# A change to a kernel

A Trainium2 kernel in raw Bass. Each change is traced through the code before it is run; then its result is given, and at the end why.

## The inputs

From the reference program:

~~~python
kernel_name = 'mk_cond_resid_d2_seqx_r4_4a8c89'
_drawn_inputs = setup_inputs
def setup_inputs(seed: int=0):
    np.random.seed(seed)
    _w = jnp.asarray
    def _rec_inputs():
        import jax
        import jax.numpy as jnp
        _rk = jax.random.key(seed)
        x = -7.109e-05 + 0.9999 * jax.random.normal(jax.random.fold_in(_rk, 1), (128, 64, 512), jnp.float32)
        _lenS = 64 - jax.random.randint(jax.random.fold_in(_rk, 7), (128,), 0, max(1, 64 // 4) + 1, jnp.int32)
        _lenS2 = 64 - jax.random.randint(jax.random.fold_in(_rk, 8), (128,), 0, max(1, 64 // 4) + 1, jnp.int32)
        itok_B_0_7 = jax.random.randint(jax.random.fold_in(_rk, 11), (128,), 0, 8, jnp.int32)
        itok_B_1_198 = jax.random.randint(jax.random.fold_in(_rk, 12), (128,), 1, 199, jnp.int32)
        return (x, itok_B_0_7, itok_B_1_198)
    x, itok_B_0_7, itok_B_1_198 = _rec_inputs()
    def _L0_cond_setup():
        import jax, jax.numpy as jnp
        import numpy as np
        B, C, D, T, N_SUBJECTS = (128, 64, 64, 512, 8)
        key = jax.random.key(seed)
        kx, ks, kw = jax.random.split(key, 3)
        x = jax.random.normal(kx, (B, C, T), dtype=jnp.float32)
        subjects = jax.random.randint(ks, (B,), 0, N_SUBJECTS, dtype=jnp.int64)
        weights = jax.random.normal(kw, (N_SUBJECTS, C, D), dtype=jnp.float32) * (1.0 / C ** 0.5)
        return {'x': x, 'subjects': subjects, 'weights': weights}
    _L0_cond_all = _L0_cond_setup()
    _L0_cond_in = {k: v for k, v in _L0_cond_all.items() if k in ('weights',)}
    del _L0_cond_all
    def _L1_cond_setup():
        import jax, jax.numpy as jnp
        import numpy as np
        B, C, T = (128, 64, 512)
        S, D = (200, 64)
        key = jax.random.key(seed)
        k1, k2, k3 = jax.random.split(key, 3)
        x = jax.random.normal(k1, (B, C, T), dtype=jnp.float32)
        conditions = jax.random.randint(k2, (B,), 0, S, dtype=jnp.int64)
        weights = jax.random.normal(k3, (S, C, D), dtype=jnp.float32) / jnp.sqrt(jnp.float32(C))
        return {'x': x, 'conditions': conditions, 'weights': weights}
    _L1_cond_all = _L1_cond_setup()
    _L1_cond_in = {k: v for k, v in _L1_cond_all.items() if k in ('weights',)}
    del _L1_cond_all
    return {'x': x, 'itok_B_0_7': itok_B_0_7, 'itok_B_1_198': itok_B_1_198, 'L0_cond_weights': _L0_cond_in['weights'], 'L1_cond_weights': _L1_cond_in['weights']}
def setup_inputs(seed=0):
    import zlib
    import numpy as np
    out = dict(_drawn_inputs(seed))
    spreads = {}
    factors = {}
    for name, (base, spread) in spreads.items():
        noise = np.random.default_rng([zlib.crc32(name.encode()), seed]).standard_normal(out[name].shape)
        drawn = base * np.exp(spread * noise) if base else spread * noise
        out[name] = jnp.asarray(drawn.astype(out[name].dtype))
    for name, factor in factors.items():
        out[name] = (out[name] * factor).astype(out[name].dtype)
    return out
~~~

## The kernel

This version passes the check below.

~~~python
import concourse.bass as bass
from concourse import mybir
from contextlib import ExitStack
def kernel_body(
    nc: bass.Bass,
    x_dram: bass.AP,
    subject_dram: bass.AP,
    cond_dram: bass.AP,
    w0_dram: bass.AP,
    w1_dram: bass.AP,
    out_dram: bass.AP,
):
    fp32 = mybir.dt.float32
    i32 = mybir.dt.int32
    ALU = mybir.AluOpType
    B, C, T = x_dram.shape
    S0 = w0_dram.shape[0]
    P = 2 * C
    J = 2
    Q = C // J
    PAIRS = B // 2
    SLOT = 4
    SLOTS = B // SLOT
    GROUP = 4
    GROUPS = SLOTS // GROUP
    GPAIRS = 2 * GROUP
    CHUNK = 2
    CHUNKS = SLOTS // CHUNK
    assert CHUNK == 2
    BANK = 512
    assert B == P and T == BANK and GPAIRS * C == BANK
    ROWS = S0 * C // P
    D_RING = 4
    M_RING = 2
    M_BANK = 6
    Y_BANKS = 6
    TURN = 8
    TURNS = C // TURN
    W1_RING = 3
    POOL = mybir.EngineType.Pool
    HALVES = [slice(0, C), slice(C, P)]
    x_view = x_dram.rearrange("(s b) (p j) t -> (b p) s (j t)", b=SLOT, j=J)
    out_view = out_dram.rearrange("(p h) c t -> (h c) p t", h=2)
    ctx = ExitStack()
    with ctx:
        def sb(name, shape, dt):
            return ctx.enter_context(nc.sbuf_tensor(name, shape, dt))
        def sem(name):
            return ctx.enter_context(nc.semaphore(name))
        xy = sb("xy", [P, SLOTS, J * T], fp32)
        w0_rows = sb("w0_rows", [P, ROWS, C], fp32)
        w0t = sb("w0t", [P, S0 * C], fp32)
        w1_rows = sb("w1_rows", [B, C, C], fp32)
        w1 = sb("w1", [P, PAIRS, C], fp32)
        w0t_diag = sb("w0t_diag", [P, D_RING, GPAIRS, P], fp32)
        m = sb("m", [P, M_RING, GROUP, J, C], fp32)
        ident = sb("ident", [P, P], fp32)
        cond = sb("cond", [B, 1], i32)
        subjects = sb("subjects", [1, B], i32)
        psum = ctx.enter_context(nc.psum_tensor("psum", [P, 8, BANK], fp32))
        w0_psum = psum[0:C, 7, :]
        s_cond = sem("s_cond")
        s_subjects = sem("s_subjects")
        s_w0_rows = sem("s_w0_rows")
        s_gather = sem("s_gather")
        s_gather_sent = sem("s_gather_sent")
        s_zeros = sem("s_zeros")
        s_ident = sem("s_ident")
        s_d_clear = sem("s_d_clear")
        s_w0_turned = sem("s_w0_turned")
        s_w0t = sem("s_w0t")
        s_w1_plus = sem("s_w1_plus")
        s_w1_turned = sem("s_w1_turned")
        s_w1_v = sem("s_w1_v")
        s_w1_s = sem("s_w1_s")
        s_w0_diag = sem("s_w0_diag")
        s_m_psum = sem("s_m_psum")
        s_m_v = sem("s_m_v")
        s_m_s = sem("s_m_s")
        s_y_psum = sem("s_y_psum")
        s_y_v = sem("s_y_v")
        s_y_s = sem("s_y_s")
        s_x = [sem(f"s_x{n}") for n in range(CHUNKS)]
        s_out = [sem(f"s_out{n}") for n in range(CHUNKS)]
        block = ctx.enter_context(nc.Block())
        @block.sync
        def _(sp):
            sp.dma_start(cond[:, :], cond_dram.rearrange("(b o) -> b o", o=1)).then_inc(s_cond, 16)
            for n in range(CHUNKS):
                slots = slice(n * CHUNK, (n + 1) * CHUNK)
                sp.dma_start(xy[:, slots, :], x_view[:, slots, :]).then_inc(s_x[n], 16)
            for n in range(CHUNKS):
                sp.wait_ge(s_y_v, SLOT * (n + 1))
                sp.wait_ge(s_y_s, SLOT * (n + 1))
                pairs = slice(n * 2 * CHUNK, (n + 1) * 2 * CHUNK)
                sp.dma_start(out_view[:, pairs, :],
                             xy[:, n * CHUNK:(n + 1) * CHUNK, :].rearrange("q s (h t) -> q (s h) t", h=2)
                             ).then_inc(s_out[n], 16)
            for n in range(CHUNKS):
                sp.wait_ge(s_out[n], 16)
        @block.gpsimd
        def _(pool):
            nc.gpsimd.memset(ident[:, :], 0.0).then_inc(s_zeros, 1)
            pool.wait_ge(s_zeros, 1)
            nc.gpsimd.affine_select(out=ident[:, :], in_=ident[:, :], compare_op=ALU.not_equal, fill=1.0,
                                    base=0, pattern=[[-1, P]], channel_multiplier=1).then_inc(s_ident, 1)
            pool.wait_ge(s_cond, 16)
            nc.gpsimd.indirect_dma_start(
                out=w1_rows[:, :, :].rearrange("b d e -> b (d e)"), out_offset=None,
                in_=w1_dram.rearrange("s d e -> s (d e)"),
                in_offset=bass.IndirectOffsetOnAxis(ap=cond[:, 0:1], axis=0),
                engine_sem=s_gather_sent).then_inc(s_gather, 16)
            pool.wait_ge(s_ident, 1)
            pool.wait_ge(s_gather, 16)
            pool.wait_ge(s_subjects, 16)
            pool.wait_ge(s_d_clear, 2)
            pool.wait_ge(s_w0t, 4)
            for g in range(GROUPS):
                if g >= D_RING:
                    pool.wait_ge(s_m_psum, g - D_RING + 1)
                first = g * 2 * GPAIRS
                _, picked = nc.values_load_multi_w_load_instructions(
                    subjects[0:1, first:first + 2 * GPAIRS], engines=(POOL,), min_val=0, max_val=S0 - 1,
                    skip_runtime_bounds_check_because="subjects index the 8 matrices")
                for n in range(2 * GPAIRS):
                    h, rows = n % 2, HALVES[n % 2]
                    nc.gpsimd.tensor_copy(w0t_diag[rows, g % D_RING, n // 2, h * C:(h + 1) * C],
                                          w0t[rows, bass.ds(picked[n] * C, C)]).then_inc(s_w0_diag, 1)
        @block.tensor
        def _(pe):
            pe.wait_ge(s_ident, 1)
            pe.wait_ge(s_w0_rows, 16)
            for z in range(ROWS):
                last = nc.tensor.transpose(w0_psum[:, z * P:(z + 1) * P], w0_rows[:, z, :], ident[:, :])
            last.then_inc(s_w0_turned, 1)
            pe.wait_ge(s_w1_plus, 1)
            for n in range(TURNS):
                if n >= W1_RING:
                    before = n - W1_RING
                    pe.wait_ge((s_w1_v, s_w1_s)[before % 2], before // 2 + 1)
                for z in range(TURN):
                    bank = 2 * (n % W1_RING) + z // 4
                    last = nc.tensor.transpose(psum[0:C, bank, (z % 4) * B:(z % 4 + 1) * B],
                                               w1_rows[:, :, n * TURN + z], ident[:, :])
                last.then_inc(s_w1_turned, 1)
            def products(g):
                pe.wait_ge(s_w0_diag, 2 * GPAIRS * (g + 1))
                if g >= M_RING:
                    pe.wait_ge(s_m_v, 4 * (g - M_RING + 1))
                    pe.wait_ge(s_m_s, 4 * (g - M_RING + 1))
                for k in range(GPAIRS):
                    last = nc.tensor.matmul(psum[:, M_BANK + g % M_RING, k * C:(k + 1) * C],
                                            w0t_diag[:, g % D_RING, k, :], w1[:, g * GPAIRS + k, :],
                                            start=True, stop=True)
                last.then_inc(s_m_psum, 1)
            def apply(g):
                pe.wait_ge(s_m_v, 4 * (g + 1))
                pe.wait_ge(s_m_s, 4 * (g + 1))
                for v in range(g * GROUP // 2, (g + 1) * GROUP // 2):
                    pe.wait_ge(s_x[v], 16)
                    for j in range(J):
                        for r in range(SLOT):
                            rows = slice(r * Q, (r + 1) * Q)
                            if j == 0 and SLOT * v + r >= Y_BANKS:
                                pe.wait_ge(s_y_v, SLOT * v + r - Y_BANKS + 1)
                                pe.wait_ge(s_y_s, SLOT * v + r - Y_BANKS + 1)
                            for w, columns in enumerate(HALVES):
                                last = nc.tensor.matmul(psum[columns, (SLOT * v + r) % Y_BANKS, :],
                                                        m[rows, g % M_RING, 2 * v + w - g * GROUP, j, :],
                                                        xy[rows, 2 * v + w, j * T:(j + 1) * T],
                                                        start=j == 0, stop=j == J - 1)
                    last.then_inc(s_y_psum, 1)
            pe.wait_ge(s_w1_v, TURNS // 2)
            pe.wait_ge(s_w1_s, TURNS // 2)
            products(0)
            for g in range(GROUPS):
                if g + 1 < GROUPS:
                    products(g + 1)
                apply(g)
        def copy_w1(eng, copy, done, n):
            eng.wait_ge(s_w1_turned, n + 1)
            bank = 2 * (n % W1_RING)
            turned = psum[0:C, bank:bank + 2, :].rearrange("q z (k p h) -> q h p (z k)", h=2, k=4)
            for h, rows in enumerate(HALVES):
                last = copy(w1[rows, :, n * TURN:(n + 1) * TURN], turned[:, h, :, :])
            last.then_inc(done, 1)
        def copy_m(eng, copy, done, h, g):
            eng.wait_ge(s_m_psum, g + 1)
            if g >= M_RING:
                eng.wait_ge(s_y_psum, (g - M_RING + 1) * GROUP // 2)
            for j in range(J):
                of = psum[(2 * h + j) * Q:(2 * h + j + 1) * Q, M_BANK + g % M_RING, :].rearrange(
                    "q (u a e) -> q a u e", a=2, e=C)
                for a in range(2):
                    quarter = slice((2 * a + h) * Q, (2 * a + h + 1) * Q)
                    copy(m[quarter, g % M_RING, :, j, :], of[:, a, :, :]).then_inc(done, 1)
        def copy_y(eng, copy, done, w, v):
            eng.wait_ge(s_y_psum, v + 1)
            for r in range(SLOT):
                copy(xy[HALVES[r % 2], 2 * v + w, (r // 2) * T:(r // 2 + 1) * T],
                     psum[HALVES[w], (SLOT * v + r) % Y_BANKS, :]).then_inc(done, 1)
        def copies(eng, copy, w1_done, m_done, y_done, half):
            for n in range(half, TURNS, 2):
                copy_w1(eng, copy, w1_done, n)
            copy_m(eng, copy, m_done, half, 0)
            copy_m(eng, copy, m_done, half, 1)
            for g in range(GROUPS):
                for v in range(g * GROUP // 2, (g + 1) * GROUP // 2):
                    copy_y(eng, copy, y_done, half, v)
                if g + M_RING < GROUPS:
                    copy_m(eng, copy, m_done, half, g + M_RING)
        @block.vector
        def _(dve):
            nc.vector.memset(w0t_diag[:, 0:2, :, :], 0.0).then_inc(s_d_clear, 1)
            dve.wait_ge(s_gather_sent, 1)
            nc.vector.memset(w0t_diag[:, 2:4, :, :], 0.0).then_inc(s_d_clear, 1)
            dve.wait_ge(s_ident, 1)
            dve.wait_ge(s_w0_turned, 1)
            turned = w0_psum.rearrange("q (y j s k) -> q j s k y", y=J, j=J, s=S0)
            one = ident[0:C, 0:C].rearrange("q (o k y j) -> q j o k y", o=1, y=J, j=J)
            for rows in HALVES:
                for j in range(J):
                    nc.vector.tensor_tensor(
                        w0t[rows, :].rearrange("q (s j k y) -> q j s k y", s=S0, j=J, y=J)[:, j, :, :, :],
                        turned[:, j, :, :, :],
                        one[:, j, :, :, :].to_broadcast((C, S0, Q // J, J)), ALU.add).then_inc(s_w0t, 1)
            dve.wait_ge(s_gather, 16)
            diagonal = w1_rows[:, :, :].rearrange("b d e -> b (d e)")[:, ::C + 1]
            nc.vector.tensor_scalar_add(diagonal, diagonal, 1.0).then_inc(s_w1_plus, 1)
            copies(dve, nc.vector.tensor_copy, s_w1_v, s_m_v, s_y_v, 0)
        @block.scalar
        def _(act):
            act.dma_start(w0_rows[:, :, :], w0_dram.rearrange("s (k j) d -> (s k) j d", j=ROWS)
                          ).then_inc(s_w0_rows, 16)
            act.dma_start(subjects[:, :], subject_dram.rearrange("(o b) -> o b", o=1)).then_inc(s_subjects, 16)
            copies(act, nc.scalar.copy, s_w1_s, s_m_s, s_y_s, 1)
_INS = ['x', 'itok_B_0_7', 'itok_B_1_198', 'L0_cond_weights', 'L1_cond_weights']
_OUTS = [((128, 64, 512), 'float32')]
def kernel(**inputs):
    import numpy as _np
    import concourse.bacc as _bacc
    from concourse import mybir as _mybir
    from concourse.bass_utils import run_bass_kernel_spmd as _run
    nc = _bacc.Bacc("TRN2", target_bir_lowering=False, num_devices=1)
    arrays, args = {}, []
    for name in _INS:
        a = _np.ascontiguousarray(inputs[name])
        arrays[f"in_{name}_dram"] = a
        args.append(nc.dram_tensor(f"in_{name}_dram", a.shape, _mybir.dt.from_np(a.dtype), kind="ExternalInput").ap())
    for i, (shape, dtype) in enumerate(_OUTS):
        dt = _mybir.dt.from_np(_np.dtype(dtype))
        args.append(nc.dram_tensor(f"out_{i}_dram", shape, dt, kind="ExternalOutput").ap())
    kernel_body(nc, *args)
    r = _run(nc, [arrays], core_ids=[0])
    got = tuple(r.results[0][f"out_{i}_dram"] for i in range(len(_OUTS)))
    return got[0]
~~~

## The check

Each version is built for the chip and then run in the instruction-level simulator with its race detector on. The run must end, and the outputs must be finite and agree with the reference within bounds. A version can fail by a data race, a semaphore race, a deadlock, NaN or inf, wrong values, a read of memory that it has not written, or a refusal by the build. The simulator fills memory that was never written with NaN and refuses most reads of bytes that still belong to an earlier tile.

## Change 1, to the kernel above

~~~diff
--- before.py
+++ after.py
@@ -18,27 +18,24 @@
     P = 2 * C
     J = 2
     Q = C // J
-    PAIRS = B // 2
     SLOT = 4
     SLOTS = B // SLOT
-    GROUP = 4
-    GROUPS = SLOTS // GROUP
-    GPAIRS = 2 * GROUP
-    CHUNK = 2
-    CHUNKS = SLOTS // CHUNK
-    assert CHUNK == 2
+    UNIT = 2 * SLOT
+    UNITS = B // UNIT
     BANK = 512
-    assert B == P and T == BANK and GPAIRS * C == BANK
+    assert B == P and T == BANK and UNIT * C == BANK
     ROWS = S0 * C // P
-    D_RING = 4
-    M_RING = 2
+    BLOCKS = [(0, 1), (1, 3), (4, 4), (8, 4), (12, 4)]
+    M_COLUMNS = 4
+    M_RING = 8
     M_BANK = 6
-    Y_BANKS = 6
+    Y_RING = 3
     TURN = 8
     TURNS = C // TURN
-    W1_RING = 3
+    W1_RING = 4
     POOL = mybir.EngineType.Pool
     HALVES = [slice(0, C), slice(C, P)]
+    QUARTERS = [slice(r * Q, (r + 1) * Q) for r in range(SLOT)]
     x_view = x_dram.rearrange("(s b) (p j) t -> (b p) s (j t)", b=SLOT, j=J)
     out_view = out_dram.rearrange("(p h) c t -> (h c) p t", h=2)
     ctx = ExitStack()
@@ -51,9 +48,9 @@
         w0_rows = sb("w0_rows", [P, ROWS, C], fp32)
         w0t = sb("w0t", [P, S0 * C], fp32)
         w1_rows = sb("w1_rows", [B, C, C], fp32)
-        w1 = sb("w1", [P, PAIRS, C], fp32)
-        w0t_diag = sb("w0t_diag", [P, D_RING, GPAIRS, P], fp32)
-        m = sb("m", [P, M_RING, GROUP, J, C], fp32)
+        w1 = sb("w1", [P, UNITS * SLOT, C], fp32)
+        w0b = sb("w0b", [P, UNITS * SLOT, C], fp32)
+        m = sb("m", [P, 2, M_RING, J, C], fp32)
         ident = sb("ident", [P, P], fp32)
         cond = sb("cond", [B, 1], i32)
         subjects = sb("subjects", [1, B], i32)
@@ -63,41 +60,36 @@
         s_subjects = sem("s_subjects")
         s_w0_rows = sem("s_w0_rows")
         s_gather = sem("s_gather")
-        s_gather_sent = sem("s_gather_sent")
         s_zeros = sem("s_zeros")
         s_ident = sem("s_ident")
-        s_d_clear = sem("s_d_clear")
         s_w0_turned = sem("s_w0_turned")
         s_w0t = sem("s_w0t")
         s_w1_plus = sem("s_w1_plus")
         s_w1_turned = sem("s_w1_turned")
         s_w1_v = sem("s_w1_v")
         s_w1_s = sem("s_w1_s")
-        s_w0_diag = sem("s_w0_diag")
+        s_w0b = sem("s_w0b")
         s_m_psum = sem("s_m_psum")
         s_m_v = sem("s_m_v")
         s_m_s = sem("s_m_s")
         s_y_psum = sem("s_y_psum")
         s_y_v = sem("s_y_v")
         s_y_s = sem("s_y_s")
-        s_x = [sem(f"s_x{n}") for n in range(CHUNKS)]
-        s_out = [sem(f"s_out{n}") for n in range(CHUNKS)]
+        s_x = [sem(f"s_x{n}") for n in range(UNITS)]
+        s_out = [sem(f"s_out{n}") for n in range(UNITS)]
         block = ctx.enter_context(nc.Block())
         @block.sync
         def _(sp):
-            sp.dma_start(cond[:, :], cond_dram.rearrange("(b o) -> b o", o=1)).then_inc(s_cond, 16)
-            for n in range(CHUNKS):
-                slots = slice(n * CHUNK, (n + 1) * CHUNK)
-                sp.dma_start(xy[:, slots, :], x_view[:, slots, :]).then_inc(s_x[n], 16)
-            for n in range(CHUNKS):
-                sp.wait_ge(s_y_v, SLOT * (n + 1))
-                sp.wait_ge(s_y_s, SLOT * (n + 1))
-                pairs = slice(n * 2 * CHUNK, (n + 1) * 2 * CHUNK)
-                sp.dma_start(out_view[:, pairs, :],
-                             xy[:, n * CHUNK:(n + 1) * CHUNK, :].rearrange("q s (h t) -> q (s h) t", h=2)
-                             ).then_inc(s_out[n], 16)
-            for n in range(CHUNKS):
-                sp.wait_ge(s_out[n], 16)
+            for v in range(UNITS):
+                sp.dma_start(xy[:, 2 * v:2 * v + 2, :], x_view[:, 2 * v:2 * v + 2, :]).then_inc(s_x[v], 16)
+            for v in range(UNITS):
+                sp.wait_ge(s_y_v, SLOT * (v + 1))
+                sp.wait_ge(s_y_s, SLOT * (v + 1))
+                sp.dma_start(out_view[:, SLOT * v:SLOT * (v + 1), :],
+                             xy[:, 2 * v:2 * v + 2, :].rearrange("q s (h t) -> q (s h) t", h=2)
+                             ).then_inc(s_out[v], 16)
+            for v in range(UNITS):
+                sp.wait_ge(s_out[v], 16)
         @block.gpsimd
         def _(pool):
             nc.gpsimd.memset(ident[:, :], 0.0).then_inc(s_zeros, 1)
@@ -108,24 +100,17 @@
             nc.gpsimd.indirect_dma_start(
                 out=w1_rows[:, :, :].rearrange("b d e -> b (d e)"), out_offset=None,
                 in_=w1_dram.rearrange("s d e -> s (d e)"),
-                in_offset=bass.IndirectOffsetOnAxis(ap=cond[:, 0:1], axis=0),
-                engine_sem=s_gather_sent).then_inc(s_gather, 16)
-            pool.wait_ge(s_ident, 1)
-            pool.wait_ge(s_gather, 16)
+                in_offset=bass.IndirectOffsetOnAxis(ap=cond[:, 0:1], axis=0)).then_inc(s_gather, 16)
             pool.wait_ge(s_subjects, 16)
-            pool.wait_ge(s_d_clear, 2)
             pool.wait_ge(s_w0t, 4)
-            for g in range(GROUPS):
-                if g >= D_RING:
-                    pool.wait_ge(s_m_psum, g - D_RING + 1)
-                first = g * 2 * GPAIRS
+            for first in range(0, B, 2 * UNIT):
                 _, picked = nc.values_load_multi_w_load_instructions(
-                    subjects[0:1, first:first + 2 * GPAIRS], engines=(POOL,), min_val=0, max_val=S0 - 1,
+                    subjects[0:1, first:first + 2 * UNIT], engines=(POOL,), min_val=0, max_val=S0 - 1,
                     skip_runtime_bounds_check_because="subjects index the 8 matrices")
-                for n in range(2 * GPAIRS):
-                    h, rows = n % 2, HALVES[n % 2]
-                    nc.gpsimd.tensor_copy(w0t_diag[rows, g % D_RING, n // 2, h * C:(h + 1) * C],
-                                          w0t[rows, bass.ds(picked[n] * C, C)]).then_inc(s_w0_diag, 1)
+                for n in range(2 * UNIT):
+                    v, odd, r = (first + n) // UNIT, n // SLOT % 2, n % SLOT
+                    nc.gpsimd.tensor_copy(w0b[HALVES[odd], v * SLOT + r, :],
+                                          w0t[HALVES[odd], bass.ds(picked[n] * C, C)]).then_inc(s_w0b, 1)
         @block.tensor
         def _(pe):
             pe.wait_ge(s_ident, 1)
@@ -133,87 +118,92 @@
             for z in range(ROWS):
                 last = nc.tensor.transpose(w0_psum[:, z * P:(z + 1) * P], w0_rows[:, z, :], ident[:, :])
             last.then_inc(s_w0_turned, 1)
+            of = ident[:, :].rearrange("q (v o r) -> q o v r", o=2, r=SLOT)
             pe.wait_ge(s_w1_plus, 1)
             for n in range(TURNS):
                 if n >= W1_RING:
                     before = n - W1_RING
                     pe.wait_ge((s_w1_v, s_w1_s)[before % 2], before // 2 + 1)
                 for z in range(TURN):
-                    bank = 2 * (n % W1_RING) + z // 4
-                    last = nc.tensor.transpose(psum[0:C, bank, (z % 4) * B:(z % 4 + 1) * B],
-                                               w1_rows[:, :, n * TURN + z], ident[:, :])
+                    for odd, rows in enumerate(HALVES):
+                        last = nc.tensor.matmul(psum[rows, n % W1_RING, z * C:(z + 1) * C],
+                                                w1_rows[:, :, n * TURN + z], of[:, odd, :, :],
+                                                start=True, stop=True)
                 last.then_inc(s_w1_turned, 1)
-            def products(g):
-                pe.wait_ge(s_w0_diag, 2 * GPAIRS * (g + 1))
-                if g >= M_RING:
-                    pe.wait_ge(s_m_v, 4 * (g - M_RING + 1))
-                    pe.wait_ge(s_m_s, 4 * (g - M_RING + 1))
-                for k in range(GPAIRS):
-                    last = nc.tensor.matmul(psum[:, M_BANK + g % M_RING, k * C:(k + 1) * C],
-                                            w0t_diag[:, g % D_RING, k, :], w1[:, g * GPAIRS + k, :],
-                                            start=True, stop=True)
-                last.then_inc(s_m_psum, 1)
-            def apply(g):
-                pe.wait_ge(s_m_v, 4 * (g + 1))
-                pe.wait_ge(s_m_s, 4 * (g + 1))
-                for v in range(g * GROUP // 2, (g + 1) * GROUP // 2):
-                    pe.wait_ge(s_x[v], 16)
+            def products(k):
+                first, n = BLOCKS[k]
+                pe.wait_ge(s_w0b, UNIT * (first + n))
+                if k >= 1:
+                    pe.wait_ge(s_m_v, k)
+                    pe.wait_ge(s_m_s, k)
+                for v in range(first, first + n):
                     for j in range(J):
                         for r in range(SLOT):
-                            rows = slice(r * Q, (r + 1) * Q)
-                            if j == 0 and SLOT * v + r >= Y_BANKS:
-                                pe.wait_ge(s_y_v, SLOT * v + r - Y_BANKS + 1)
-                                pe.wait_ge(s_y_s, SLOT * v + r - Y_BANKS + 1)
-                            for w, columns in enumerate(HALVES):
-                                last = nc.tensor.matmul(psum[columns, (SLOT * v + r) % Y_BANKS, :],
-                                                        m[rows, g % M_RING, 2 * v + w - g * GROUP, j, :],
-                                                        xy[rows, 2 * v + w, j * T:(j + 1) * T],
-                                                        start=j == 0, stop=j == J - 1)
-                    last.then_inc(s_y_psum, 1)
+                            for odd, rows in enumerate(HALVES):
+                                at = (v % M_COLUMNS * J + j) * C
+                                last = nc.tensor.matmul(psum[QUARTERS[r], M_BANK + odd, at:at + C],
+                                                        w0b[rows, v * SLOT + r, j * Q:(j + 1) * Q],
+                                                        w1[rows, v * SLOT + r, :], start=True, stop=True)
+                last.then_inc(s_m_psum, 1)
+            def apply(k):
+                first, n = BLOCKS[k]
+                pe.wait_ge(s_m_v, k + 1)
+                pe.wait_ge(s_m_s, k + 1)
+                for v in range(first, first + n):
+                    pe.wait_ge(s_x[v], 16)
+                    for a in range(2):
+                        step = 2 * v + a
+                        if step >= Y_RING:
+                            pe.wait_ge(s_y_v, 2 * (step - Y_RING + 1))
+                            pe.wait_ge(s_y_s, 2 * (step - Y_RING + 1))
+                        for j in range(J):
+                            for h in range(2):
+                                r = 2 * a + h
+                                for odd, columns in enumerate(HALVES):
+                                    last = nc.tensor.matmul(psum[columns, 2 * (step % Y_RING) + h, :],
+                                                            m[QUARTERS[r], odd, v % M_RING, j, :],
+                                                            xy[QUARTERS[r], 2 * v + odd, j * T:(j + 1) * T],
+                                                            start=j == 0, stop=j == J - 1)
+                        last.then_inc(s_y_psum, 1)
             pe.wait_ge(s_w1_v, TURNS // 2)
             pe.wait_ge(s_w1_s, TURNS // 2)
             products(0)
-            for g in range(GROUPS):
-                if g + 1 < GROUPS:
-                    products(g + 1)
-                apply(g)
+            for k in range(len(BLOCKS)):
+                if k + 1 < len(BLOCKS):
+                    products(k + 1)
+                apply(k)
         def copy_w1(eng, copy, done, n):
             eng.wait_ge(s_w1_turned, n + 1)
-            bank = 2 * (n % W1_RING)
-            turned = psum[0:C, bank:bank + 2, :].rearrange("q z (k p h) -> q h p (z k)", h=2, k=4)
-            for h, rows in enumerate(HALVES):
-                last = copy(w1[rows, :, n * TURN:(n + 1) * TURN], turned[:, h, :, :])
-            last.then_inc(done, 1)
-        def copy_m(eng, copy, done, h, g):
-            eng.wait_ge(s_m_psum, g + 1)
-            if g >= M_RING:
-                eng.wait_ge(s_y_psum, (g - M_RING + 1) * GROUP // 2)
-            for j in range(J):
-                of = psum[(2 * h + j) * Q:(2 * h + j + 1) * Q, M_BANK + g % M_RING, :].rearrange(
-                    "q (u a e) -> q a u e", a=2, e=C)
-                for a in range(2):
-                    quarter = slice((2 * a + h) * Q, (2 * a + h + 1) * Q)
-                    copy(m[quarter, g % M_RING, :, j, :], of[:, a, :, :]).then_inc(done, 1)
-        def copy_y(eng, copy, done, w, v):
-            eng.wait_ge(s_y_psum, v + 1)
-            for r in range(SLOT):
-                copy(xy[HALVES[r % 2], 2 * v + w, (r // 2) * T:(r // 2 + 1) * T],
-                     psum[HALVES[w], (SLOT * v + r) % Y_BANKS, :]).then_inc(done, 1)
-        def copies(eng, copy, w1_done, m_done, y_done, half):
-            for n in range(half, TURNS, 2):
+            copy(w1[:, :, n * TURN:(n + 1) * TURN],
+                 psum[:, n % W1_RING, :].rearrange("q (k p) -> q p k", k=TURN)).then_inc(done, 1)
+        def copy_m(eng, copy, done, odd, k):
+            first, n = BLOCKS[k]
+            eng.wait_ge(s_m_psum, k + 1)
+            if first + n > M_RING:
+                eng.wait_ge(s_y_psum, 2 * (first + n - M_RING))
+            at = first % M_COLUMNS * J * C
+            copy(m[:, odd, first % M_RING:first % M_RING + n, :, :].rearrange("q v j e -> q (v j e)"),
+                 psum[:, M_BANK + odd, at:at + n * J * C]).then_inc(done, 1)
+        def copy_y(eng, copy, done, odd, step):
+            v, a = step // 2, step % 2
+            eng.wait_ge(s_y_psum, step + 1)
+            if a == 0:
+                eng.wait_ge(s_y_psum, step + 2)
+            for h in range(2):
+                copy(xy[HALVES[h], 2 * v + odd, a * T:(a + 1) * T],
+                     psum[HALVES[odd], 2 * (step % Y_RING) + h, :]).then_inc(done, 1)
+        def copies(eng, copy, w1_done, m_done, y_done, odd):
+            for n in range(odd, TURNS, 2):
                 copy_w1(eng, copy, w1_done, n)
-            copy_m(eng, copy, m_done, half, 0)
-            copy_m(eng, copy, m_done, half, 1)
-            for g in range(GROUPS):
-                for v in range(g * GROUP // 2, (g + 1) * GROUP // 2):
-                    copy_y(eng, copy, y_done, half, v)
-                if g + M_RING < GROUPS:
-                    copy_m(eng, copy, m_done, half, g + M_RING)
+            copy_m(eng, copy, m_done, odd, 0)
+            copy_m(eng, copy, m_done, odd, 1)
+            for k, (first, n) in enumerate(BLOCKS):
+                for step in range(2 * first, 2 * (first + n)):
+                    copy_y(eng, copy, y_done, odd, step)
+                if k + 2 < len(BLOCKS):
+                    copy_m(eng, copy, m_done, odd, k + 2)
         @block.vector
         def _(dve):
-            nc.vector.memset(w0t_diag[:, 0:2, :, :], 0.0).then_inc(s_d_clear, 1)
-            dve.wait_ge(s_gather_sent, 1)
-            nc.vector.memset(w0t_diag[:, 2:4, :, :], 0.0).then_inc(s_d_clear, 1)
             dve.wait_ge(s_ident, 1)
             dve.wait_ge(s_w0_turned, 1)
             turned = w0_psum.rearrange("q (y j s k) -> q j s k y", y=J, j=J, s=S0)
@@ -230,6 +220,7 @@
             copies(dve, nc.vector.tensor_copy, s_w1_v, s_m_v, s_y_v, 0)
         @block.scalar
         def _(act):
+            act.dma_start(cond[:, :], cond_dram.rearrange("(b o) -> b o", o=1)).then_inc(s_cond, 16)
             act.dma_start(w0_rows[:, :, :], w0_dram.rearrange("s (k j) d -> (s k) j d", j=ROWS)
                           ).then_inc(s_w0_rows, 16)
             act.dma_start(subjects[:, :], subject_dram.rearrange("(o b) -> o b", o=1)).then_inc(s_subjects, 16)
~~~

### Trace

1. The diff in order.
 - Constants: GROUP, CHUNK and D_RING go. UNIT=8 and UNITS=16 arrive, with BLOCKS, M_COLUMNS=4, M_RING=8, Y_RING=3, W1_RING=4 and QUARTERS.
 - Buffers: `w0t_diag` goes, `w0b` [128,64,64] arrives, and `m` becomes [128,2,8,2,64].
 - Semaphores: `s_gather_sent` and `s_d_clear` go, `s_w0_diag` becomes `s_w0b`, and `s_x`/`s_out` have 16 entries each.
 - SP: loads and stores run per unit. The `cond` load moves to ACT.
 - Pool: waits on ident, gather and clear go. Copies go to `w0b`, written once.
 - PE: W1 turning becomes matmuls with permuted identity columns into banks 0-3. Products go to banks 6/7 by `odd`, apply to banks 0-5 by step.
 - Copies: `copy_w1`, `copy_m` and `copy_y` are rewritten. DVE loses two memsets.

2. Space per partition: xy 128 KiB, w0_rows 1, w0t 2, w1_rows 16, w1 16, w0b 16, m 8, ident 0.5, subjects 0.5 and a small cond. That is about 188 KiB. The Trainium skill's page on SBUF gives about 208 KiB usable on this chip, so the space fits.

3. Input layout. `x_view` puts batch 4s+b, channel 2p+j at partition 32b+p, slot s, column half j. With slot 2v+odd and r=b, the batch is 8v+4odd+r. Does Pool agree? `v, odd, r = (first + n) // UNIT, n // SLOT % 2, n % SLOT`: for first=16, n=13, the batch is 29, giving v=3, odd=1, r=1, and 24+4+1=29. The last is 127: v=15, odd=1, r=3, index 63 of 64.

4. W0. `w0t` has partition d on both halves and columns s*64+j*32+p, from unchanged code. Copies stay inside their own half. The slice `j*Q:(j+1)*Q` gives 32 output rows p for channel 2p+j. Pool waits `s_w0t` 4 and `s_subjects` 16. The removed waits covered ident (not read later here), `w1_rows` (not read by Pool) and the cleared diagonal (gone). Each byte of `w0b` is written once before its read, so no ring wait is owed.

5. W1 turning. lhsT `w1_rows[:, :, e]` is [128,64] and rhs `of[:, odd, :, :]` is ident columns 8v+4odd+r, 64 of them. The output [64,64] is partition d, column 4v+r. `copy_w1` views 512 columns as k=8, p=64, so w1[d+64*odd, 4v+r, 8n+k] is filled on all 128 partitions. The multi-dim rhs against a flat output has 64 elements on each side; no printed rule forbids it. `start=True, stop=True` makes each one a separate group. A later start in the bank clears bits only, by the Trainium skill's PSUM page, so earlier columns keep their data.
 Ring: n=4 reuses bank 0 and waits s_w1_v>=1 (n=0). n=5 waits s_w1_s>=1. n=7 waits s_w1_s>=2 (n=3). Each is the right engine and count. The final waits are 4 and 4.

6. Source ordering of W1: DVE waits `s_gather` 16, adds the diagonal and signals `s_w1_plus`; PE waits for it. `cond` is sent from ACT at its start and Pool waits `s_cond` 16. Without `engine_sem` nobody waits on the sent signal, since both memsets went too.

7. Products. Operands are partitions 64*odd..+64, stationary 32 columns, output at partition 32r, moving 64 columns. Starts are at 0/32/64/96, legal tile positions. Could two row tiles meet in one bank? Row tile odd always writes `M_BANK + odd`, so each bank sees a single row tile. Columns: v%4=3, j=1 gives at=448, end 512. Bank 7 also held `w0_psum`; DVE's reads of it precede its `s_w1_plus` and W1 copies, and PE waits for those.
 Waits: `s_w0b` is 8, 32, 64, 96, 128. For k=1, s_m_v and s_m_s must be 1; for k=4, 4. `copy_m` increments once per block, so the prior contents have been read out of both banks.

8. copy_m. k=0: m columns 0, at=0, 128 elements. k=1: ring 1..3, at=128, 384 elements, end 512. k=2: ring 4..7. k=3: ring 0..3, waiting s_y_psum>=8, so units 0-3 are applied. k=4: ring 4..7, waiting 16, so units 0-7 are applied. The PSUM order (v, j, e) equals the flattened `m` order, and partition 32r+p is where apply reads `QUARTERS[r]`.

9. Apply. Step 2v+a, h gives r=2a+h; the bank is 2*(step%3)+h. Within a step each bank sees one row tile r, with `odd` choosing the column half, so j=0 start and j=1 accumulation pair up in one bank x quadrants. Step 3 returns to banks 0/1 with another row tile; it waits 2 on both copy semaphores, meaning step 0 copied. Step 31 waits 58, steps 0..28. DVE and ACT read one bank at different quadrants, which the PSUM page allows.

10. In-place writes. Step 2v's copy writes columns 0:T across all four quarters. Step 2v+1 still reads quarters 2 and 3 there. Is that a race? `if a == 0: eng.wait_ge(s_y_psum, step + 2)` holds the copy until step 2v+1 finishes. The a=1 copy waits step+1=2v+2, which also covers both. The skill's TensorE page has matmuls completing in program order, so the increment on the last covers the earlier ones.

11. Does that longer wait lock the ring? PE step 5 needs copies through step 2; copy 2 needs count 4, reached after step 3. Step 6 needs copy 3, also count 4. Step 7 needs copy 4, needing count 6, reached after step 5. No cycle there.
 Block order: PE runs products 0, 1, apply 0, products 2, apply 1, products 3, apply 2. Engines run copy_m 0, 1, steps 0-1, copy_m 2, steps 2-7, copy_m 3. Products(2) needs copy_m 1, already ahead of any y copy. Apply(1) step 4 needs copy 1, before copy_m 2. Step 5 needs copy 2, behind copy_m 2, whose products(2) was issued earlier. Apply(2) step 11 needs copy 8, behind copy_m 3, which needs products(3) and count 8, both earlier. Products(4) needs copy_m 3, likewise reachable; copy_m 4 needs count 16, after apply(2). The chain advances to the end.

12. Output. `copy_y` writes half h, slot 2v+odd, column half a. The store reads pair 4v+2odd+a with partition half h, batch 8v+4odd+2a+h, the same batch as r=2a+h. SP waits 4(v+1) on both counters; each step adds 2, each unit 4. Final values 64 match, and every `s_out` is awaited.

13. Weighing: the riskiest new access is the a=0 overwrite of `xy` beneath the second step's reads, closed by the `step + 2` wait. Remaining doubt sits in builder acceptance of the permuted-identity operand and the 64x32 tiles, neither of which any printed rule rejects. The forecast is a pass.

Verdict before the run: it passes the check (chance of passing: 88 in 100).

### Result

The version failed with a data race.

~~~text
RaceCondition: Serialization hazard (Pool instruction with Q7 core 4 reading SBUF partitions 64-79 then Pool instruction with Q7 core 0 reading SBUF partitions 64-79): the earlier instruction completes at semaphore $103 >= 16 and engine Pool has only waited for $103 >= 0 when the current instruction issues; two Q7 cores both reading, or both writing, the same 16 SBUF partitions at the same time can corrupt data and hang the Pool engine (seen on trn2 hardware). Make the Pool engine wait for the earlier instruction's completion before it issues the current one.
Earlier instruction:
I-142 :  PL DMACopy out=[dt.float32@w1_rows_set:[[4096, 128], [1, 4096]]] in=[dt.float32@in_L1_cond_weights_dram_set:[[4096, 200], [1, 4096]], dt.int32@cond_set:[[1, 128], [1, 1]], R[Pool_last_index_140]] queue=qPoolDynamic mode=Copy oob_is_err=True cce_op=AluOpType.bypass single_packet=False ant_dge_precooked=False  update:S[s_gather]+=16
Current instruction:
I-206 :  PL TensorCopy out=[dt.float32@w0b_set+262144:[[4096, 64], [1, 64]]] in=[dt.float32@w0t_set:R[Pool_tmp_213][[512, 64], [1, 64]]]  update:S[s_w0b]++1
~~~

## Trying a fix

The gather I-142 adds 16 to `s_gather`, so its completion at $103 >= 16 is that semaphore's. I-206 is the `tensor_copy` for n=4: offset 262144 = 64 * 4096, partition 64 of `w0b`, index 0. Pool cores count from the operand's start, so core 0 reads `w0t` partitions 64-79. In the gather core 4 has those partitions, likely for `cond`. Pool waits for `s_subjects` and `s_w0t`; DVE raises the latter before its own gather wait, so neither implies the gather ended. The change deleted `pool.wait_ge(s_gather, 16)`; step 4 weighed only data. Pool needs it back before all copies. The deleted `s_ident` wait needs no return: DVE waits for `s_ident` before raising `s_w0t`. Between the copies that start at partition 64, core 0 always has 64-79.

~~~diff
--- before.py
+++ after.py
@@ -102,4 +102,5 @@
                 in_=w1_dram.rearrange("s d e -> s (d e)"),
                 in_offset=bass.IndirectOffsetOnAxis(ap=cond[:, 0:1], axis=0)).then_inc(s_gather, 16)
+            pool.wait_ge(s_gather, 16)
             pool.wait_ge(s_subjects, 16)
             pool.wait_ge(s_w0t, 4)
~~~

Every Pool copy now issues after all 16 increments of the gather, so core 4 has finished with partitions 64-79. The gather depends only on `cond` and earlier Pool work, so no cycle arises; buffers and counts are untouched. The remaining risk is that the detector wants a direct `s_ident` wait instead of the chain through `s_w0t`, or that a later fault was hidden. The rechecked rings and banks make a pass likely. Chance of passing: 88 in 100.

The patched version passed the check.

The pass confirms that waiting on `s_gather` removes the reported hazard and that the check needs no direct `s_ident` wait; the patched version was not run on a chip. The patch cures the fault. It gives up the overlap of the gather with Pool's copies, including n=0 to 3, which start at partition 0 and keep their cores; a wait just before n=4 looks sufficient, though untested. The role of `cond` stays a guess. Core 0 has partitions 64-79 only in a copy that starts at partition 64, and partitions 0-15 in one that starts at 0, so no two copies put different cores on the same 16 partitions.

## Why change 1 failed

The deciding rule is in the message: two Q7 cores may not both read, or both write, the same 16 partitions at once, whether or not data passes between the instructions. Before the change, `pool.wait_ge(s_gather, 16)` kept the gather before the copies of `w0t` that start at partition 64. A chip can be harmed too: the message says that the hazard was seen on trn2 hardware and can corrupt data or hang Pool. Whether this kernel's timing hits it there was not run.

The trace in hindsight. Step 4 went wrong. It listed the removed waits and dismissed the gather wait with "`w1_rows` (not read by Pool)". That assumed the wait protected only data dependence on the gathered bytes. It never asked whether the gather itself, a Pool instruction run by Q7 cores, could still be active when `w0t[HALVES[odd], ...]` is read from partition 64.

The printed code gave the signs: `ap=cond[:, 0:1]` spans 128 partitions, the copies alternate between start partitions 0 and 64 in runs of four, and no Pool wait left by the change follows from `s_gather`.

Step 6 traced the gather only to DVE and did not look at Pool's next instructions. Step 13 therefore ranked the `xy` overwrite as the riskiest access, when the unordered Pool pair was. The deciding figures of steps 2, 7 and 9 hold: about 188 KiB, the `s_w0b` counts, and the wait of 58 at step 31.

To carry over. When a change removes a wait of Pool on its own work, an indirect DMA included, check each pair of Pool instructions that it leaves unordered: where their operands start at different partitions, two Q7 cores can both read, or both write, the same 16 partitions even though no data passes between the two instructions.
